# Splitting the last projection store by batch pair, and cutting and placing the softmax inverse sums in two column halves

A Trainium2 kernel in raw Bass, reviewed for correctness before it was run.

## The reference

~~~python
import numpy as np
import jax
import jax.numpy as jnp
def _softmax(x, axis=-1):
    return jax.nn.softmax(x, axis=axis)
def _gelu(x):
    return jax.nn.gelu(x, approximate=True)
def _silu(x):
    return jax.nn.silu(x)
def _sigmoid(x):
    return jax.nn.sigmoid(x)
def _layernorm(x, axis=-1, eps=1e-05):
    m = jnp.mean(x, axis=axis, keepdims=True)
    v = jnp.var(x, axis=axis, keepdims=True)
    return (x - m) / jnp.sqrt(v + eps)
def _scatter_add(tgt, idx, src, axis=0):
    return tgt.at[idx].add(src)
def _segment_sum(src, seg, n):
    return jax.ops.segment_sum(src, seg, n)
kernel_name = 'mk_audio_tower_d1_tok_audfeat512_r4_f575de'
def setup_inputs(seed: int=0):
    np.random.seed(seed)
    _w = jnp.asarray
    def _rec_inputs():
        import jax
        import jax.numpy as jnp
        _rk = jax.random.key(seed)
        x = -0.000124254 + 0.999853 * jax.random.normal(jax.random.fold_in(_rk, 1), (64, 256, 128), jnp.float32)
        return x
    x = _rec_inputs()
    def _L0_tok_setup():
        import jax, jax.numpy as jnp
        import numpy as np
        CONTEXT = 5
        DILATION = 1
        IN_DIM = 128
        OUT_DIM = 128
        EPS = 1e-05
        def _tdnn(x, W, b, gamma, beta):
            K = W.reshape(OUT_DIM, CONTEXT, IN_DIM).transpose(1, 2, 0)
            y = jax.lax.conv_general_dilated(x, K, window_strides=(1,), padding='VALID', rhs_dilation=(DILATION,), dimension_numbers=('NWC', 'WIO', 'NWC')) + b
            mean = jnp.mean(y, axis=(0, 1))
            var = jnp.mean(jnp.square(y - mean), axis=(0, 1))
            y = (y - mean) * (gamma * jax.lax.rsqrt(var + EPS)) + beta
            return jax.nn.relu(y)
        key = jax.random.key(seed)
        k1, k2, k3, k4, k5 = jax.random.split(key, 5)
        x = jax.random.normal(k1, (64, 250, IN_DIM), dtype=jnp.float32)
        fan_in = IN_DIM * CONTEXT
        bound = 1.0 / np.sqrt(fan_in)
        W = jax.random.uniform(k2, (OUT_DIM, fan_in), minval=-bound, maxval=bound, dtype=jnp.float32)
        b = jax.random.uniform(k3, (OUT_DIM,), minval=-bound, maxval=bound, dtype=jnp.float32)
        gamma = jnp.ones((OUT_DIM,), dtype=jnp.float32)
        beta = jnp.zeros((OUT_DIM,), dtype=jnp.float32)
        return {'x': x, 'W': W, 'b': b, 'gamma': gamma, 'beta': beta}
    _L0_tok_all = _L0_tok_setup()
    _L0_tok_in = {k: v for k, v in _L0_tok_all.items() if k in ('W', 'b', 'gamma', 'beta')}
    del _L0_tok_all
    def _L0_attn_setup():
        import jax, jax.numpy as jnp
        import numpy as np
        H_HEADS = 8
        HIDDEN = 128
        D_K = HIDDEN // H_HEADS
        def rel_shift(x):
            B, H, T, P = x.shape
            x = jnp.pad(x, ((0, 0), (0, 0), (0, 0), (1, 0)))
            x = x.reshape(B, H, P + 1, T)[:, :, 1:, :]
            return x.reshape(B, H, T, P)
        key = jax.random.key(seed)
        ks = jax.random.split(key, 16)
        B, T = (4, 256)
        P = 2 * T - 1
        s = 0.02
        inp = {'x': jax.random.normal(ks[0], (B, T, HIDDEN), dtype=jnp.float32), 'pos_emb': jax.random.normal(ks[1], (1, P, HIDDEN), dtype=jnp.float32), 'Wq': jax.random.normal(ks[2], (HIDDEN, HIDDEN), dtype=jnp.float32) * s, 'bq': jnp.zeros((HIDDEN,), dtype=jnp.float32), 'Wk': jax.random.normal(ks[3], (HIDDEN, HIDDEN), dtype=jnp.float32) * s, 'bk': jnp.zeros((HIDDEN,), dtype=jnp.float32), 'Wv': jax.random.normal(ks[4], (HIDDEN, HIDDEN), dtype=jnp.float32) * s, 'bv': jnp.zeros((HIDDEN,), dtype=jnp.float32), 'Wp': jax.random.normal(ks[5], (HIDDEN, HIDDEN), dtype=jnp.float32) * s, 'bp': jnp.zeros((HIDDEN,), dtype=jnp.float32), 'Wo': jax.random.normal(ks[6], (HIDDEN, HIDDEN), dtype=jnp.float32) * s, 'bo': jnp.zeros((HIDDEN,), dtype=jnp.float32), 'pos_bias_u': jax.random.normal(ks[7], (H_HEADS, D_K), dtype=jnp.float32) * s, 'pos_bias_v': jax.random.normal(ks[8], (H_HEADS, D_K), dtype=jnp.float32) * s}
        return inp
    _L0_attn_all = _L0_attn_setup()
    _L0_attn_in = {k: v for k, v in _L0_attn_all.items() if k in ('pos_emb', 'Wq', 'bq', 'Wk', 'bk', 'Wv', 'bv', 'Wp', 'bp', 'Wo', 'bo', 'pos_bias_u', 'pos_bias_v')}
    del _L0_attn_all
    def _L0_ffn_setup():
        import jax, jax.numpy as jnp
        import numpy as np
        MARK_AX, OP_ADD, OP_SUB = (0, 1, 2)
        ALU_LO, ALU_HI = (16, 32)
        AX_CARRY_LO, AX_CARRY_HI = (48, 64)
        OPCODE_BASE = 80
        OUTPUT_LO, OUTPUT_HI, CARRY = (128, 144, 160)
        NIB_A, NIB_B, OP_START = (0, 1, 10)
        RESULT, CARRY_OUT = (100, 101)
        GE_POS, GE_DIM = (8, 160)
        OPC_ADD, OPC_SUB = (25, 26)
        B, S, D = (8, 1024, 128)
        def _decode_nibble(x, base):
            return jnp.argmax(x[..., base:base + 16] > 0.5, axis=-1).astype(x.dtype)
        def _pipeline(h, W, b):
            for i in range(3):
                h = jnp.einsum('bspd,od->bspo', h, W[i]) + b[i]
                if i < 2:
                    h = jax.nn.relu(h)
            return h
        key = jax.random.key(seed)
        kx, k1, k2, k3, k4 = jax.random.split(key, 5)
        x_bd = jax.random.uniform(kx, (B, S, D), dtype=jnp.float32)
        Wa = jax.random.normal(k1, (3, GE_DIM, GE_DIM), dtype=jnp.float32) * 0.05
        ba = jax.random.normal(k2, (3, GE_DIM), dtype=jnp.float32) * 0.05
        Ws = jax.random.normal(k3, (3, GE_DIM, GE_DIM), dtype=jnp.float32) * 0.05
        bs = jax.random.normal(k4, (3, GE_DIM), dtype=jnp.float32) * 0.05
        return {'x_bd': x_bd, 'Wa': Wa, 'ba': ba, 'Ws': Ws, 'bs': bs}
    _L0_ffn_all = _L0_ffn_setup()
    _L0_ffn_in = {k: v for k, v in _L0_ffn_all.items() if k in ('Wa', 'ba', 'Ws', 'bs')}
    del _L0_ffn_all
    return {'x': x, 'L0_tok_W': _L0_tok_in['W'], 'L0_tok_b': _L0_tok_in['b'], 'L0_tok_gamma': _L0_tok_in['gamma'], 'L0_tok_beta': _L0_tok_in['beta'], 'L0_attn_pos_emb': _L0_attn_in['pos_emb'], 'L0_attn_Wq': _L0_attn_in['Wq'], 'L0_attn_bq': _L0_attn_in['bq'], 'L0_attn_Wk': _L0_attn_in['Wk'], 'L0_attn_bk': _L0_attn_in['bk'], 'L0_attn_Wv': _L0_attn_in['Wv'], 'L0_attn_bv': _L0_attn_in['bv'], 'L0_attn_Wp': _L0_attn_in['Wp'], 'L0_attn_bp': _L0_attn_in['bp'], 'L0_attn_Wo': _L0_attn_in['Wo'], 'L0_attn_bo': _L0_attn_in['bo'], 'L0_attn_pos_bias_u': _L0_attn_in['pos_bias_u'], 'L0_attn_pos_bias_v': _L0_attn_in['pos_bias_v'], 'L0_ffn_Wa': _L0_ffn_in['Wa'], 'L0_ffn_ba': _L0_ffn_in['ba'], 'L0_ffn_Ws': _L0_ffn_in['Ws'], 'L0_ffn_bs': _L0_ffn_in['bs']}
def reference(x, L0_tok_W, L0_tok_b, L0_tok_gamma, L0_tok_beta, L0_attn_pos_emb, L0_attn_Wq, L0_attn_bq, L0_attn_Wk, L0_attn_bk, L0_attn_Wv, L0_attn_bv, L0_attn_Wp, L0_attn_bp, L0_attn_Wo, L0_attn_bo, L0_attn_pos_bias_u, L0_attn_pos_bias_v, L0_ffn_Wa, L0_ffn_ba, L0_ffn_Ws, L0_ffn_bs):
    import jax
    import jax.numpy as jnp
    def _L0_tok_ref(x, W, b, gamma, beta):
        import jax, jax.numpy as jnp
        import numpy as np
        CONTEXT = 5
        DILATION = 1
        IN_DIM = 128
        OUT_DIM = 128
        EPS = 1e-05
        def _tdnn(x, W, b, gamma, beta):
            K = W.reshape(OUT_DIM, CONTEXT, IN_DIM).transpose(1, 2, 0)
            y = jax.lax.conv_general_dilated(x, K, window_strides=(1,), padding='VALID', rhs_dilation=(DILATION,), dimension_numbers=('NWC', 'WIO', 'NWC')) + b
            mean = jnp.mean(y, axis=(0, 1))
            var = jnp.mean(jnp.square(y - mean), axis=(0, 1))
            y = (y - mean) * (gamma * jax.lax.rsqrt(var + EPS)) + beta
            return jax.nn.relu(y)
        return _tdnn(x, W, b, gamma, beta)
    def _L0_attn_ref(x, pos_emb, Wq, bq, Wk, bk, Wv, bv, Wp, bp, Wo, bo, pos_bias_u, pos_bias_v):
        import jax, jax.numpy as jnp
        import numpy as np
        H_HEADS = 8
        HIDDEN = 128
        D_K = HIDDEN // H_HEADS
        def rel_shift(x):
            B, H, T, P = x.shape
            x = jnp.pad(x, ((0, 0), (0, 0), (0, 0), (1, 0)))
            x = x.reshape(B, H, P + 1, T)[:, :, 1:, :]
            return x.reshape(B, H, T, P)
        B, T, _ = x.shape
        Hh, d = (H_HEADS, D_K)
        scale = 1.0 / jnp.sqrt(jnp.asarray(d, dtype=x.dtype))
        q = (x @ Wq + bq).reshape(B, T, Hh, d)
        k = (x @ Wk + bk).reshape(B, T, Hh, d).transpose(0, 2, 1, 3)
        v = (x @ Wv + bv).reshape(B, T, Hh, d).transpose(0, 2, 1, 3)
        P = pos_emb.shape[1]
        p = (pos_emb @ Wp + bp).reshape(pos_emb.shape[0], P, Hh, d).transpose(0, 2, 1, 3)
        q_u = (q + pos_bias_u).transpose(0, 2, 1, 3)
        q_v = (q + pos_bias_v).transpose(0, 2, 1, 3)
        matrix_bd = jnp.matmul(q_v, p.transpose(0, 1, 3, 2))
        matrix_bd = rel_shift(matrix_bd)[:, :, :, :T] * scale
        scores = jnp.matmul(q_u, k.transpose(0, 1, 3, 2)) * scale + matrix_bd
        attn = jax.nn.softmax(scores.astype(jnp.float32), axis=-1).astype(x.dtype)
        out = jnp.matmul(attn, v)
        out = out.transpose(0, 2, 1, 3).reshape(B, T, Hh * d)
        return out @ Wo + bo
    def _L0_ffn_ref(x_bd, Wa, ba, Ws, bs):
        import jax, jax.numpy as jnp
        import numpy as np
        MARK_AX, OP_ADD, OP_SUB = (0, 1, 2)
        ALU_LO, ALU_HI = (16, 32)
        AX_CARRY_LO, AX_CARRY_HI = (48, 64)
        OPCODE_BASE = 80
        OUTPUT_LO, OUTPUT_HI, CARRY = (128, 144, 160)
        NIB_A, NIB_B, OP_START = (0, 1, 10)
        RESULT, CARRY_OUT = (100, 101)
        GE_POS, GE_DIM = (8, 160)
        OPC_ADD, OPC_SUB = (25, 26)
        B, S, D = (8, 1024, 128)
        def _decode_nibble(x, base):
            return jnp.argmax(x[..., base:base + 16] > 0.5, axis=-1).astype(x.dtype)
        def _pipeline(h, W, b):
            for i in range(3):
                h = jnp.einsum('bspd,od->bspo', h, W[i]) + b[i]
                if i < 2:
                    h = jax.nn.relu(h)
            return h
        x = x_bd
        Bsz, seq, _ = x.shape
        x_ge = jnp.zeros((Bsz, seq, GE_POS, GE_DIM), dtype=x.dtype)
        x_ge = x_ge.at[..., 0, NIB_A].set(_decode_nibble(x, ALU_LO))
        x_ge = x_ge.at[..., 1, NIB_A].set(_decode_nibble(x, ALU_HI))
        x_ge = x_ge.at[..., 0, NIB_B].set(_decode_nibble(x, AX_CARRY_LO))
        x_ge = x_ge.at[..., 1, NIB_B].set(_decode_nibble(x, AX_CARRY_HI))
        x_ge = x_ge.at[..., :, OP_START + OPC_ADD].set(x[..., OPCODE_BASE + OPC_ADD][..., None])
        x_ge = x_ge.at[..., :, OP_START + OPC_SUB].set(x[..., OPCODE_BASE + OPC_SUB][..., None])
        mark = x[..., MARK_AX] > 0.5
        m_add = mark & (x[..., OP_ADD] > 0.5)
        m_sub = mark & ~(x[..., OP_ADD] > 0.5) & (x[..., OP_SUB] > 0.5)
        active = (m_add | m_sub).astype(x.dtype)
        y_add = _pipeline(x_ge, Wa, ba)
        y_sub = _pipeline(x_ge, Ws, bs)
        y = jnp.where(m_add[..., None, None], y_add, jnp.where(m_sub[..., None, None], y_sub, x_ge))
        res_lo = jnp.clip(jnp.round(y[..., 0, RESULT]), 0, 15).astype(jnp.int32)
        res_hi = jnp.clip(jnp.round(y[..., 1, RESULT]), 0, 15).astype(jnp.int32)
        oh_lo = jax.nn.one_hot(res_lo, 16, dtype=x.dtype) * active[..., None]
        oh_hi = jax.nn.one_hot(res_hi, 16, dtype=x.dtype) * active[..., None]
        carry = (jnp.round(y[..., 1, CARRY_OUT]) > 0.5).astype(x.dtype) * active
        out = x
        out = out.at[..., OUTPUT_LO:OUTPUT_LO + 16].add(2.0 * oh_lo)
        out = out.at[..., OUTPUT_HI:OUTPUT_HI + 16].add(2.0 * oh_hi)
        out = out.at[..., CARRY].add(carry)
        return out
    h = _L0_tok_ref(x, L0_tok_W, L0_tok_b, L0_tok_gamma, L0_tok_beta)
    h = h + _L0_attn_ref(_layernorm(h, axis=-1), L0_attn_pos_emb, L0_attn_Wq, L0_attn_bq, L0_attn_Wk, L0_attn_bk, L0_attn_Wv, L0_attn_bv, L0_attn_Wp, L0_attn_bp, L0_attn_Wo, L0_attn_bo, L0_attn_pos_bias_u, L0_attn_pos_bias_v)
    h = h + _L0_ffn_ref(_layernorm(h, axis=-1), L0_ffn_Wa, L0_ffn_ba, L0_ffn_Ws, L0_ffn_bs)
    return h
_drawn_inputs = setup_inputs
def setup_inputs(seed=0):
    import zlib
    import numpy as np
    out = dict(_drawn_inputs(seed))
    spreads = {'L0_tok_gamma': (1.0, 0.2),
     'L0_tok_beta': (0.0, 0.1),
     'L0_attn_bq': (0.0, 0.8),
     'L0_attn_bk': (0.0, 2.0),
     'L0_attn_bv': (0.0, 0.1),
     'L0_attn_bp': (0.0, 2.0),
     'L0_attn_bo': (0.0, 0.1)}
    factors = {'L0_tok_b': 64.0,
     'L0_attn_pos_emb': 8.0,
     'L0_attn_Wq': 8.0,
     'L0_attn_Wk': 8.0,
     'L0_attn_Wv': 4.528,
     'L0_attn_Wp': 8.0,
     'L0_attn_pos_bias_u': 25.029,
     'L0_attn_pos_bias_v': 8.0}
    for name, (base, spread) in spreads.items():
        noise = np.random.default_rng([zlib.crc32(name.encode()), seed]).standard_normal(out[name].shape)
        drawn = base * np.exp(spread * noise) if base else spread * noise
        out[name] = jnp.asarray(drawn.astype(out[name].dtype))
    for name, factor in factors.items():
        out[name] = (out[name] * factor).astype(out[name].dtype)
    return out
~~~

## The kernel before

This version passed the check below.

Parts that the change does not touch are left out, as marked.

~~~python
import concourse.bass as bass
from concourse import mybir
from concourse.alu_op_type import AluOpType as ALU
from contextlib import ExitStack
F32 = mybir.dt.float32
BF16 = mybir.dt.bfloat16
ACT = mybir.ActivationFunctionType
AX_X = mybir.AxisListType.X
PARTS = 128
QUERY_GROUPS, QUERY_SLOTS = (2, 0, 1, 0), (0, 1, 1, 2, 2, 3)
KEY_GROUPS, KEY_SLOTS = (0, 0, 1, 2), (0, 1, 2, 1, 2, 3)
GROUPS, SLOTS = len(QUERY_GROUPS), len(QUERY_SLOTS)
KEY_PART = tuple(KEY_GROUPS[g] for g in KEY_SLOTS)
EPS = 1e-5
def wait(engine, semaphore, value):
    if not (isinstance(value, int) and value <= 0):
        engine.wait_ge(semaphore, value)
def dram(ap, offset, pattern):
    return bass.AP(tensor=ap.tensor, offset=offset, ap=pattern)
class Shapes:
    def __init__(self, x, conv_w, pos_emb, pos_bias_u):
        self.B, self.S, self.D = x.shape
# ... lines 23 to 37 left out
def build(nc, x, tok_w, tok_b, tok_gamma, tok_beta, pos_emb, wq, bq, wk, bk, wv, bv, wp, bp, wo, bo, bias_u, bias_v,
          out):
    s = Shapes(x, tok_w, pos_emb, bias_u)
    scratch = {
        "q": nc.dram_tensor("scratch_q", [GROUPS * PARTS, s.ROW], BF16, kind="Internal").ap(),
        "k": nc.dram_tensor("scratch_k", [GROUPS * PARTS, s.ROW], BF16, kind="Internal").ap(),
        "p": nc.dram_tensor("scratch_p", [s.H * s.PROWS, s.PW], BF16, kind="Internal").ap(),
        "v": nc.dram_tensor("scratch_v", [s.H * PARTS, s.B * 2 * s.VW], F32, kind="Internal").ap(),
        "h": nc.dram_tensor("scratch_h", [2 * s.TT, s.B * s.D], F32, kind="Internal").ap(),
        "o": nc.dram_tensor("scratch_o", [s.H * 2 * s.B // 16 * PARTS, 4 * s.TT], F32, kind="Internal").ap(),
    }
    with ExitStack() as ctx:
        ident = ctx.enter_context(nc.sbuf_tensor("ident", [PARTS, PARTS], F32))
        ones = ctx.enter_context(nc.sbuf_tensor("ones", [PARTS, PARTS], F32))
        eps = ctx.enter_context(nc.sbuf_tensor("eps", [PARTS, 1], F32))
        zeros = ctx.enter_context(nc.sbuf_tensor("zeros", [PARTS, 1], F32))
        with ExitStack() as early:
            y = early.enter_context(nc.sbuf_tensor("y", [PARTS, s.ROW], F32))
            norm = early.enter_context(nc.sbuf_tensor("norm", [PARTS, 8], F32))
            w_qkv = early.enter_context(nc.sbuf_tensor("w_qkv", [PARTS, 3, s.D], F32))
            biases = early.enter_context(nc.sbuf_tensor("biases", [PARTS, 8], F32))
            bv_stack = early.enter_context(nc.sbuf_tensor("bv_stack", [3, 4 * s.D], BF16))
            ones_bf = early.enter_context(nc.sbuf_tensor("ones_bf", [3, PARTS], BF16))
# ... lines 61 to 65 left out
def opener(nc, ctx):
    def sb(name, shape, dt=F32):
        return ctx.enter_context(nc.sbuf_tensor(name, shape, dt))
    def ps(name, shape=(PARTS, 512), dt=F32):
        return ctx.enter_context(nc.psum_tensor(name, list(shape), dt))
    def sem(name):
        return ctx.enter_context(nc.semaphore(name))
    return sb, ps, sem
def conv_block(nc, s, x, tok_w, tok_b, tok_gamma, tok_beta, pos_emb, wq, bq, wk, bk, wv, bv, wp, bp, bias_u, bias_v,
               w_qkv, biases, bv_stack, ones_bf, ident, ones, eps, zeros, y, norm, scratch):
    U = 4
    STEPS = s.PAIRS // U
    NT = 2 * s.T
    with ExitStack() as ctx:
# ... lines 80 to 135 left out
        def _(sp):
# ... lines 137 to 165 left out
            for slot in range(SLOTS):
                sp.dma_start(dram(scratch["p"], s.PW * s.DK * slot,
                                  [[s.PW * s.PROWS, s.H], [s.PW, s.DK], [1, s.PW]]),
                             pos_parts[:, KEY_PART[slot], :]).then_inc(tables_stored, 16)
            for part in range(3):
                sp.dma_start(dram(scratch["p"], s.PW * (SLOTS * s.DK + part), [[s.PW * s.PROWS, s.H], [1, s.PW]]),
# ... lines 172 to 175 left out
        def _(pool):
# ... lines 177 to 186 left out
            nc.gpsimd.affine_select(out=head_mask[:, :], in_=head_mask[:, :], compare_op=ALU.is_ge, fill=0.0, base=0,
                                    pattern=[[-s.DK, s.H]], channel_multiplier=1).then_inc(mask_set, 1)
            pool.wait_ge(mask_set, 2)
            nc.gpsimd.affine_select(out=head_mask[:, :], in_=head_mask[:, :], compare_op=ALU.is_ge, fill=0.0,
# ... lines 191 to 280 left out
        def _(dve):
            dve.wait_ge(weights_loaded, 160)
            nc.vector.tensor_scalar(biases[:, 5:6], biases[:, 0:1], biases[:, 3:4], s.SCALE, ALU.add, ALU.mult).then_inc(setup, 1)
            nc.vector.tensor_scalar(biases[:, 6:7], biases[:, 4:5], biases[:, 3:4], s.SCALE, ALU.subtract, ALU.mult)\
              .then_inc(setup, 1)
            nc.vector.memset(pos_f[:, s.P:s.PW], 0.0).then_inc(setup, 1)
# ... lines 287 to 295 left out
            done = 6
            for full, left, part, cut in ((bv_row, bv_row, bv_parts, bias_cut), (c_f, c_f, c_parts, pos_cut),
                                          (pos_f, pos_r, pos_parts, pos_cut)):
                nc.vector.tensor_copy(part[:, 0, :], full[:, :]).then_inc(setup, 1)
                dve.wait_ge(setup, done + 1)
                nc.vector.tensor_tensor(left[:, :], full[:, :], part[:, 0, :], ALU.subtract).then_inc(setup, 1)
                dve.wait_ge(setup, done + 2)
                nc.vector.tensor_copy(part[:, 1, :], left[:, :]).then_inc(setup, 1)
                dve.wait_ge(setup, done + 3)
                nc.vector.tensor_tensor(part[:, 2, :], left[:, :], part[:, 1, :], ALU.subtract).then_inc(cut, 1)
                done += 3
            with dve.Fori(0, s.PAIRS) as n:
                dve.wait_ge(y_copied, n + 1)
                nc.vector.bn_stats(stats[:, bass.ds(n, 1), :].rearrange("p a b -> p (a b)"),
                                   y[:, bass.ds(NT * n, NT)]).then_inc(stats_done, 1)
            dve.wait_ge(stats_done, s.PAIRS)
            nc.vector.bn_aggr(mv[:, 0:2], stats[:, :, :].rearrange("p a b -> p (a b)")).then_inc(moments_ready, 1)
            dve.wait_ge(std_ready, 1)
            nc.vector.reciprocal(mv[:, 4:5], mv[:, 2:3]).then_inc(norm_step, 1)
            dve.wait_ge(norm_step, 1)
            dve.wait_ge(vec_loaded, 48)
# ... lines 317 to 319 left out
            dve.wait_ge(norm_step, 3)
            nc.vector.tensor_tensor(norm[:, 1:2], vec[:, 2:3], mv[:, 3:4], ALU.subtract)
def project_block(nc, s, w_qkv, biases, bv_stack, ones_bf, ident, eps, zeros, y, norm, scratch):
    U = 4
    STEPS = s.PAIRS // U
    NT = 2 * s.T
    GB = 2 * U
    with ExitStack() as ctx:
        sb, ps, sem = opener(nc, ctx)
        h_t = sb("h_t", [PARTS, 2, NT])
        h_sb = sb("h_sb", [s.TT, U, 4, s.D])
        xn = sb("xn", [s.TT, 2, 4, s.D])
        xn_t = sb("xn_t", [PARTS, 2, NT])
        stats = sb("stats2", [s.TT, U, 4, 6])
        mv = sb("mv2", [s.TT, U, 4, 2])
        std = sb("std", [s.TT, U, 4])
        rstd = sb("rstd", [s.TT, U, 4])
        q_f = sb("q_f", [PARTS, 2, NT])
        k_f = sb("k_f", [PARTS, 2, NT])
        q_parts = sb("q_parts", [PARTS, 2, 3, 2, GB * s.TT], BF16)
        k_parts = sb("k_parts", [PARTS, 2, 3, GB * s.T], BF16)
        v_sb = sb("v_sb", [PARTS, 2, s.H, GB, 2, s.VW])
        h_p = [ps(f"h_p{i}") for i in range(2)]
        xn_p = [ps(f"xn_p{i}") for i in range(2)]
# ... lines 344 to 358 left out
        v_projected = sem("v_projected")
        q_biased = sem("q_biased")
        k_biased = sem("k_biased")
        v_copied = sem("v_copied")
        q_step = sem("q_step")
        k_step = sem("k_step")
        q_stored = sem("q_stored")
        kv_stored = sem("kv_stored")
        KV_STORES = GROUPS + 1
        block = ctx.enter_context(nc.Block())
        @block.sync
        def _(sp):
            def store_h(u, k):
                n = U * k + u
                sp.wait_ge(h_copied, n + 1)
                sp.dma_start(dram(scratch["h"], 2 * s.D * n,
                                  [[s.B * s.D, s.TT], [s.TT * s.B * s.D, 2], [1, 2 * s.D]]),
                             h_sb[:, u, :, :].rearrange("p (a b) c -> p a (b c)", a=2)).then_inc(h_stored[u], 16)
            def store_group(count):
                b0, slot = GB * (count - 1), bass.ds((count - 1) % 2, 1)
                sp.wait_ge(q_step, 4 * U * count)
                wait(sp, q_stored, 16 * 2 * GROUPS * count - 16 * 2 * GROUPS)
                for group, part in enumerate(QUERY_GROUPS):
                    for tile in range(2):
                        at = s.ROW * s.DK * group + s.B * s.TT * tile + b0 * s.TT
                        sp.dma_start(dram(scratch["q"], at,
                                          [[s.ROW * s.DK * GROUPS, s.H], [s.ROW, s.DK], [1, GB * s.TT]]),
                                     q_parts[:, slot, part, tile, :].rearrange("p s t -> p (s t)"))\
                          .then_inc(q_stored, 16)
                sp.wait_ge(k_step, 3 * U * count)
                wait(sp, kv_stored, 16 * KV_STORES * count - 16 * KV_STORES)
                for group, part in enumerate(KEY_GROUPS):
                    sp.dma_start(dram(scratch["k"], s.ROW * s.DK * group + b0 * s.T,
                                      [[s.ROW * s.DK * GROUPS, s.H], [s.ROW, s.DK], [1, GB * s.T]]),
                                 k_parts[:, slot, part, :].rearrange("p s t -> p (s t)")).then_inc(kv_stored, 16)
                sp.wait_ge(v_copied, 2 * U * count)
                sp.dma_start(dram(scratch["v"], b0 * 2 * s.VW,
                                  [[s.B * 2 * s.VW, PARTS], [PARTS * s.B * 2 * s.VW, s.H], [1, GB * 2 * s.VW]]),
                             v_sb[:, slot, :, :, :, :].rearrange("p s h b j c -> p (s h) (b j c)"))\
                  .then_inc(kv_stored, 16)
            def step(k):
                for u in range(U):
                    store_h(u, k)
                if not (isinstance(k, int) and k < 2):
                    store_group(k)
            step(0)
            step(1)
            store_group(1)
            with sp.Fori(2, STEPS) as k:
                step(k)
            store_group(STEPS)
            for u in range(U):
                sp.wait_ge(h_stored[u], 16 * STEPS)
            sp.wait_ge(q_stored, 16 * 2 * GROUPS * STEPS)
            sp.wait_ge(kv_stored, 16 * KV_STORES * STEPS)
        @block.gpsimd
        def _(pool):
            nc.gpsimd.memset(v_sb[:, :, :, :, :, :], 0.0).then_inc(pool_set, 1)
            pool.wait_ge(pool_set, 1)
            nc.gpsimd.memset(v_sb[:, :, :, :, :, s.DK:s.VW], 1.0).then_inc(pool_set, 1)
            pool.wait_ge(pool_set, 2)
            def cut_keys(u, k):
                n = U * k + u
                pool.wait_ge(k_biased, n + 1)
                left, zero = k_f[:, u % 2, :], zeros[:, :].to_broadcast([PARTS, NT])
                part = [k_parts[:, bass.ds(k % 2, 1), j, NT * u:NT * (u + 1)].rearrange("p s t -> p (s t)")
                        for j in range(3)]
                nc.gpsimd.tensor_tensor(left, left, part[0], ALU.subtract).then_inc(k_step, 1)
                pool.wait_ge(k_step, 3 * n + 1)
                nc.gpsimd.tensor_tensor(part[1], left, zero, ALU.add).then_inc(k_step, 1)
                pool.wait_ge(k_step, 3 * n + 2)
                nc.gpsimd.tensor_tensor(part[2], left, part[1], ALU.subtract).then_inc(k_step, 1)
            for u in range(U):
                cut_keys(u, 0)
# ... lines 433 to 436 left out
        def _(pe):
# ... lines 438 to 456 left out
            def project(u, n):
                pe.wait_ge(xn_copied, n + 1)
                wait(pe, q_biased, n)
                wait(pe, k_biased, n)
                nc.tensor.matmul(q_p[:, 0:NT], w_qkv[:, 0, :], xn_t[:, u % 2, :], start=True, stop=True)
                nc.tensor.matmul(k_p[:, 0:NT], w_qkv[:, 1, :], xn_t[:, u % 2, :], start=True, stop=True)\
                  .then_inc(qk_projected, 1)
                wait(pe, v_copied, 2 * (n - 1))
                bank = v_p[u % 2]
                nc.tensor.matmul(bank[:, :], ones_bf[:, :], bv_stack[:, :], start=True, stop=False, skip_group_check=True)
                for b in range(2):
                    for j, keys in enumerate((s.J0, s.J1)):
                        c = PARTS * (2 * b + j)
                        lhs = xn_t[:, u % 2, s.T * b + PARTS * j:s.T * b + PARTS * j + keys]
# ... lines 471 to 473 left out
            def step(k):
                for u in range(U):
                    n = U * k + u
                    turn_h(u, n)
                    if not (isinstance(k, int) and n < 2):
                        turn_xn((u - 2) % U, n - 2)
                    if not (isinstance(k, int) and n < 3):
                        project((u - 3) % U, n - 3)
            step(0)
# ... lines 483 to 490 left out
        def _(act):
            def make_h(u, n):
                wait(act, h_turned, n - 1)
                nc.scalar.activation(h_t[:, u % 2, :], y[:, bass.ds(NT * n, NT)], ACT.Relu, bias=norm[:, 1:2],
                                     scale=norm[:, 0:1]).then_inc(h_ready, 1)
            def copy_h(u, k):
# ... lines 497 to 506 left out
            def copy_xn(u, n):
                act.wait_ge(xn_turned, n + 1)
                wait(act, v_projected, n - 1)
                nc.scalar.activation(xn_t[:, u % 2, :], xn_p[u % 2][:, 0:NT], ACT.Copy).then_inc(xn_copied, 1)
            def copy_qkv(u, k):
                n = U * k + u
                act.wait_ge(qk_projected, n + 1)
                wait(act, q_step, 4 * (n - 1))
                nc.scalar.activation(q_f[:, u % 2, :], q_p[:, 0:NT], ACT.Identity, bias=biases[:, 5:6], scale=s.SCALE)\
                  .then_inc(q_biased, 1)
                wait(act, k_step, 3 * (n - 1))
                slot = bass.ds(k % 2, 1)
                if u == 0:
                    wait(act, kv_stored, 16 * KV_STORES * (k - 1))
                nc.scalar.activation(k_parts[:, slot, 0, NT * u:NT * (u + 1)].rearrange("p s t -> p (s t)"),
                                     k_p[:, 0:NT], ACT.Identity, bias=biases[:, 1:2])
# ... lines 523 to 528 left out
                for j, keys in enumerate((s.J0, s.J1)):
                    nc.scalar.activation(v_sb[0:keys, slot, :, 2 * u:2 * u + 2, j, 0:s.DK]
                                         .rearrange("p s h b d -> p (s h) b d"), src[0:keys, j, :, :, :], ACT.Copy)\
                      .then_inc(v_copied, 1)
            def step(k, last=False):
                for u in range(U):
# ... lines 535 to 557 left out
        def _(dve):
# ... lines 559 to 563 left out
            def invert(u, n):
                dve.wait_ge(std_ready, n + 1)
                nc.vector.reciprocal(rstd[:, u, :], std[:, u, :]).then_inc(rstd_ready, 1)
            def moments(u):
                for a in range(4):
# ... lines 569 to 577 left out
            def cut_queries(u, k):
                n = U * k + u
                dve.wait_ge(q_biased, n + 1)
                if u == 0:
                    wait(dve, q_stored, 16 * 2 * GROUPS * (k - 1))
                left = q_f[:, u % 2, :].rearrange("p (b a t) -> p b a t", b=2, a=2)
                part = [q_parts[:, bass.ds(k % 2, 1), j, :, 2 * s.TT * u:2 * s.TT * (u + 1)]
                        .rearrange("p s a (b t) -> p (s b) a t", b=2) for j in range(3)]
                nc.vector.tensor_copy(part[0], left).then_inc(q_step, 1)
                dve.wait_ge(q_step, 4 * n + 1)
                nc.vector.tensor_tensor(left, left, part[0], ALU.subtract).then_inc(q_step, 1)
                dve.wait_ge(q_step, 4 * n + 2)
                nc.vector.tensor_copy(part[1], left).then_inc(q_step, 1)
                dve.wait_ge(q_step, 4 * n + 3)
                nc.vector.tensor_tensor(part[2], left, part[1], ALU.subtract).then_inc(q_step, 1)
            def step(k):
                for u in range(U):
# ... lines 595 to 613 left out
def attend_block(nc, s, ident, scratch):
    UNITS = 2 * s.H
    ITERS = 4
    G = UNITS * ITERS
    IB = s.B // ITERS
    NP = IB // 2
    HALF = IB // 2
    QUAD = IB // 4
    CT = 7
    CHUNKS = s.QT // CT
    CN = CT * s.B
    STACK = SLOTS * s.DK
    CROWS = s.PROWS
    CYCLE = 2 * ITERS
    WINDOWS = 4
    WW = s.QT - 1 + PARTS
    EW = 256
    AHEAD = ITERS + 1
    HEADS = (G - 1 - AHEAD) // CYCLE
    BESIDE = (((ITERS, 6),), ((ITERS, 7), (ITERS, 8)),
              ((AHEAD, 0),), ((AHEAD, 1),), ((AHEAD, 2),), ((AHEAD, 3),), ((AHEAD, 4),), ((AHEAD, 5),))
    BEFORE = 6
    EARLY = ITERS * CHUNKS + BEFORE
    assert CHUNKS == 9 and NP == len(BESIDE)
    with ExitStack() as ctx:
# ... lines 639 to 676 left out
        o_stored = sem("o_stored")
        def wait_copied(engine, q):
            if isinstance(q, int) and q < EARLY:
                engine.wait_ge((bd_copied, bd_copied_dve)[q % 2], q // 2 + 1)
            else:
                engine.wait_ge(bd_copied, q + 1 - EARLY // 2)
        def chunk_place(j, c):
            first = (j // 2) % 2 * s.QT + CT * c
# ... lines 685 to 687 left out
        def window_rows(i):
            head, quarter, tile = i // CYCLE, (i // 2) % 4, i % 2
            first = PARTS * tile + s.T - s.QT - s.QT * quarter
            return dram(scratch["p"], head * CROWS * s.PW + first, [[s.PW, CROWS], [1, WW]])
        def query_rows(head, first, columns):
            group = s.DK * s.ROW
            return dram(scratch["q"], head * GROUPS * group + first, [[group, 3], [s.ROW, 2 * s.DK], [1, columns]])
        def key_rows(head, first, columns):
            group = s.DK * s.ROW
            return dram(scratch["k"], head * GROUPS * group + first, [[group, 2], [s.ROW, 3 * s.DK], [1, columns]])
        block = ctx.enter_context(nc.Block())
        @block.sync
        def _(sp):
            def load_position_scores(g, quarter):
# ... lines 702 to 705 left out
                sp.dma_start(bd_in[:, quarter, :, :, :].rearrange("p b j t -> p (b j t)"),
                             bd_t[:, bass.ds(unit % 2, 1), bass.ds(b0, QUAD), :, :].rearrange("p a b j t -> p (a b j t)"))\
                  .then_inc(bd_loaded[quarter], 16)
            def load_queries_keys(g, half):
                unit, head = g // ITERS, g // (2 * ITERS)
                b0 = (g % ITERS) * IB + half * HALF
                wait(sp, s_ready, NP * (g - 1) + NP // 2 * (half + 1))
                sp.dma_start(q_in[:, half, :, :].rearrange("p b t -> p (b t)"),
                             query_rows(head, ((unit % 2) * s.B + b0) * s.TT, HALF * s.TT))\
                  .then_inc(qk_loaded[half], 16)
                sp.dma_start(k_in[:, half, :, :].rearrange("p b t -> p (b t)"),
                             key_rows(head, b0 * s.T, HALF * s.T))\
                  .then_inc(qk_loaded[half], 16)
            def load_values(g, half):
                head = g // (2 * ITERS)
                b0 = (g % ITERS) * IB + half * HALF
                wait(sp, o_ready, NP // 2 * (g - 1) + NP // 4 * (half + 1))
                sp.dma_start(v_in[:, half, :, :, :].rearrange("p b j c -> p (b j c)"),
                             dram(scratch["v"], head * PARTS * s.B * 2 * s.VW + b0 * 2 * s.VW,
                                  [[s.B * 2 * s.VW, PARTS], [1, HALF * 2 * s.VW]])).then_inc(v_loaded[half], 16)
            def store_o(g):
                sp.wait_ge(o_copied, g + 1)
# ... lines 728 to 746 left out
            wait_copied(sp, EARLY - 2)
            def step(g, first=False, last=False):
                if not last:
                    load_position_scores(g + 1, 0)
# ... lines 751 to 767 left out
        def _(pool):
            PART = s.B // ITERS
# ... lines 770 to 790 left out
        def _(pe):
# ... lines 792 to 808 left out
            def scores(g, p):
                half, quarter = p // (NP // 2), p // (NP // 4)
                if p % (NP // 2) == 0:
                    pe.wait_ge(qk_loaded[half], 32 * (g + 1))
                if p % (NP // 4) == 0:
                    pe.wait_ge(bd_loaded[quarter], 16 * (g + 1))
# ... lines 815 to 835 left out
            def values(n, g, p, j):
                half = p // (NP // 2)
                if j == 0:
                    if p % (NP // 2) == 0:
                        pe.wait_ge(v_loaded[half], 16 * (g + 1))
                    if p == 0:
                        wait(pe, o_copied, g)
# ... lines 843 to 849 left out
                if j == 1:
                    last.then_inc(o_ready, 1)
            def step(g, j, more, first=False):
                for p in range(NP):
                    scores(g, p)
# ... lines 855 to 920 left out
        def _(dve):
# ... lines 922 to 926 left out
            def copy_weights(n, g, p):
                dve.wait_ge(e_turned, n + 1)
                if not (isinstance(n, int) and n < 4):
                    dve.wait_ge(o_ready, (NP // 2) * g + p // 2 - 1)
                nc.vector.tensor_copy(e_t[:, p % 4, :], e_p[p % 2][:, 0:2 * s.T]).then_inc(e_copied, 1)
            def copy_o(g):
                dve.wait_ge(o_ready, NP // 2 * (g + 1))
                wait(dve, o_stored, 16 * g)
                nc.vector.tensor_copy(o_sb[:, :, :].rearrange("p m t -> p (m t)"), o_p[:, 0:s.TT * IB // 4])\
                  .then_inc(o_copied, 1)
            def step(g, first=False):
                for p in range(NP):
                    maxima(NP * g + p, p)
                    if p == 2 and not first:
                        copy_o(g - 1)
                    if not (first and p < 1):
                        copy_weights(NP * g + p - 1, g if p else g - 1, (p - 1) % NP)
            nc.vector.memset(ones_row[:, :], 1.0).then_inc(ones_set, 1)
            nc.vector.memset(e_sb[:, :, :, s.T:EW], 0.0).then_inc(const_set, 1)
            nc.vector.memset(o_p[:, :], 0.0).then_inc(o_cleared, 1)
            for q in range(1, EARLY, 2):
                dve.wait_ge(bd_ready, q + 1)
                nc.vector.tensor_copy(chunk_place(q // CHUNKS, q % CHUNKS), chunk_made(q % CHUNKS))\
                  .then_inc(bd_copied_dve, 1)
            step(0, first=True)
            step(1)
            with dve.Fori(2, G) as g:
# ... lines 954 to 956 left out
def finish_block(nc, s, wo, bo, ident, ones, eps, zeros, scratch, out):
    U = 4
    QUARTERS = 4
    STEPS = 2 * QUARTERS
    N = STEPS * U
    TILES = 4
    NT = TILES * s.TT
    with ExitStack() as ctx:
# ... lines 965 to 969 left out
        ones_bf = sb("ones_bf4", [3, PARTS], BF16)
        o_in = sb("o_in", [PARTS, U, NT])
        sums = sb("sums", [PARTS, 2 * NT])
        inverse_parts = sb("inverse_parts", [PARTS, 3, 2 * NT], BF16)
        inverse = sb("inverse", [3 * s.H, STEPS, U * NT], BF16)
        spread_part = sb("spread_part", [s.H, PARTS], BF16)
        spread = sb("spread", [3 * s.H, PARTS], BF16)
        h_in = sb("h_in", [s.TT, U, TILES * s.D])
        o_n = sb("o_n", [PARTS, U, NT])
        r_sb = sb("r_sb", [s.TT, U, TILES, s.D])
        z_sb = sb("z_sb", [s.TT, U, TILES, s.D])
        out_sb = sb("out_sb", [s.TT, U, TILES, s.D])
        stats = sb("stats4", [s.TT, U, TILES, 6])
        mv = sb("mv4", [s.TT, U, TILES, 2])
        std = sb("std4", [s.TT, U, TILES])
        shift = sb("shift4", [s.TT, U, TILES])
        scale = sb("scale4", [s.TT, U, TILES])
        a_p = [ps(f"a_p{i}") for i in range(U)]
        inverse_p = [ps(f"inverse_p{i}") for i in range(U)]
        w_loaded = sem("w_loaded4")
        sums_loaded = sem("sums_loaded")
        sums_step = sem("sums_step")
        inverse_cut = sem("inverse_cut")
        inverse_placed = sem("inverse_placed")
        spread_ready = sem("spread_ready")
        spread_placed = sem("spread_placed")
        setup = sem("setup4")
        bias_cut = sem("bias_cut4")
        bias_stacked = sem("bias_stacked4")
        o_loaded = [sem(f"o_loaded{u}") for u in range(U)]
        h_loaded = [sem(f"h_loaded{u}") for u in range(U)]
        inverse_ready = sem("inverse_ready")
        o_normed = sem("o_normed")
        attention_ready = sem("attention_ready")
        r_ready = sem("r_ready")
        stats_done = sem("stats_done4")
        moments_ready = sem("moments_ready4")
        std_ready = sem("std_ready4")
        scale_ready = sem("scale_ready")
        coefficients_ready = sem("coefficients_ready")
        z_ready = sem("z_ready")
        out_ready = sem("out_ready")
        out_stored = [sem(f"out_stored{u}") for u in range(U)]
        def place_inverse(engine, half):
            for part in range(3):
                engine.wait_ge(inverse_cut, part + 1)
                engine.dma_start(inverse[s.H * part:s.H * (part + 1), :, 2 * NT * half:2 * NT * (half + 1)],
                                 inverse_parts[64 * half:64 * half + 64, part, :]).then_inc(inverse_placed, 16)
        block = ctx.enter_context(nc.Block())
        @block.sync
        def _(sp):
            row = 4 * s.TT
            iteration = PARTS * row
            for half in range(2):
                sp.dma_start(sums[64 * half:64 * half + 64, :].rearrange("p (b t) -> p b t", b=2),
                             dram(scratch["o"], (64 * half + s.DK) * row, [[iteration, 64], [32 * row, 2], [1, row]]))\
                  .then_inc(sums_loaded, 16)
            sp.dma_start(bo_row[0:1, :].rearrange("p (a c) -> p a c", a=TILES),
                         dram(bo, 0, [[s.D, 1], [0, TILES], [1, s.D]])).then_inc(w_loaded, 16)
            sp.dma_start(wo_sb[:, :], wo).then_inc(w_loaded, 16)
            def load(k, u):
                n = U * k + u
                wait(sp, o_normed, n - U + 1)
                sp.dma_start(o_in[:, u, :],
                             dram(scratch["o"], k * iteration + 32 * u * row,
                                  [[STEPS * iteration, s.H], [row, s.DK], [1, row]])).then_inc(o_loaded[u], 16)
                wait(sp, r_ready, n - U + 1)
                sp.dma_start(h_in[:, u, :].rearrange("p (m c) -> p m c", m=TILES),
# ... lines 1038 to 1054 left out
        def _(pool):
            def add(k, u):
                n = U * k + u
                pool.wait_ge(z_ready, n + 1)
                wait(pool, out_stored[u], 16 * k)
                nc.gpsimd.tensor_tensor(out_sb[:, u, :, :], r_sb[:, u, :, :], z_sb[:, u, :, :], ALU.add)\
                  .then_inc(out_ready, 1)
            for u in range(U):
                add(0, u)
            with pool.Fori(1, STEPS) as k:
                for u in range(U):
                    add(k, u)
        @block.tensor
        def _(pe):
            pe.wait_ge(w_loaded, 32)
            pe.wait_ge(bias_stacked, 48)
            pe.wait_ge(setup, 1)
            pe.wait_ge(spread_placed, 48)
            pe.wait_ge(inverse_placed, 96)
            def spread_inverse(k, u):
                wait(pe, o_normed, U * k + u - U + 1)
                nc.tensor.matmul(inverse_p[u][:, 0:NT], spread[:, :], inverse[:, k, NT * u:NT * u + NT],
                                 start=True, stop=True).then_inc(inverse_ready, 1)
            def project(k, u):
                n = U * k + u
                pe.wait_ge(o_normed, n + 1)
                wait(pe, r_ready, n - U + 1)
                bank = a_p[u]
                nc.tensor.matmul(bank[0:s.TT, :], ones_bf[:, 0:s.TT], bo_stack[:, :], start=True, stop=False,
                                 skip_group_check=True)
                for m in range(TILES):
                    last = nc.tensor.matmul(bank[0:s.TT, s.D * m:s.D * m + s.D], o_n[:, u, s.TT * m:s.TT * m + s.TT],
                                            wo_sb[:, :], start=False, stop=True, skip_group_check=True)
                last.then_inc(attention_ready, 1)
            def step(k, last=False):
                for u in range(U):
                    if not (last and u >= U - 2):
                        spread_inverse(k if u < 2 else k + 1, (u + 2) % U)
                    project(k, u)
# ... lines 1094 to 1100 left out
        def _(act):
# ... lines 1102 to 1118 left out
            def step(k):
                for u in range(U):
                    n = U * k + u
                    deviation(n, u)
                    if not (isinstance(k, int) and u < 2):
                        normed(n - 2, (u - 2) % U)
                    if not (isinstance(k, int) and u < 3):
                        store(k if u >= 3 else k - 1, (u - 3) % U)
            place_inverse(act, 1)
# ... lines 1128 to 1135 left out
            for u in range(U):
                act.wait_ge(out_stored[u], 16 * STEPS)
        @block.vector
        def _(dve):
            nc.vector.memset(ones_bf[:, :], 1.0).then_inc(setup, 1)
            nc.vector.tensor_copy(spread_part[:, :].rearrange("p (h v) -> p h v", h=s.H),
                                  ident[0:s.H, 0:s.H].unsqueeze(2).to_broadcast([s.H, s.H, s.DK]))\
              .then_inc(spread_ready, 1)
            dve.wait_ge(w_loaded, 32)
            nc.vector.tensor_copy(bo_parts[:, 0, :], bo_row[:, :]).then_inc(setup, 1)
            dve.wait_ge(setup, 2)
            nc.vector.tensor_tensor(bo_row[:, :], bo_row[:, :], bo_parts[:, 0, :], ALU.subtract).then_inc(setup, 1)
            dve.wait_ge(setup, 3)
            nc.vector.tensor_copy(bo_parts[:, 1, :], bo_row[:, :]).then_inc(setup, 1)
            dve.wait_ge(setup, 4)
            nc.vector.tensor_tensor(bo_parts[:, 2, :], bo_row[:, :], bo_parts[:, 1, :], ALU.subtract)\
              .then_inc(bias_cut, 1)
            dve.wait_ge(sums_loaded, 32)
            nc.vector.reciprocal(sums[:, :], sums[:, :]).then_inc(sums_step, 1)
            dve.wait_ge(sums_step, 1)
            nc.vector.tensor_copy(inverse_parts[:, 0, :], sums[:, :]).then_inc(inverse_cut, 1)
            dve.wait_ge(inverse_cut, 1)
            nc.vector.tensor_tensor(sums[:, :], sums[:, :], inverse_parts[:, 0, :], ALU.subtract).then_inc(sums_step, 1)
            dve.wait_ge(sums_step, 2)
            nc.vector.tensor_copy(inverse_parts[:, 1, :], sums[:, :]).then_inc(inverse_cut, 1)
            dve.wait_ge(inverse_cut, 2)
            nc.vector.tensor_tensor(inverse_parts[:, 2, :], sums[:, :], inverse_parts[:, 1, :], ALU.subtract)\
              .then_inc(inverse_cut, 1)
            def divide(k, u):
                n = U * k + u
                dve.wait_ge(inverse_ready, n + 1)
                dve.wait_ge(o_loaded[u], 16 * (k + 1))
                wait(dve, attention_ready, n - U + 1)
                nc.vector.tensor_tensor(o_n[:, u, :], o_in[:, u, :], inverse_p[u][:, 0:NT], ALU.mult)\
                  .then_inc(o_normed, 1)
            def residual(k, u):
                n = U * k + u
                dve.wait_ge(attention_ready, n + 1)
                dve.wait_ge(h_loaded[u], 16 * (k + 1))
                wait(dve, out_ready, n - U + 1)
                nc.vector.tensor_tensor(r_sb[:, u, :, :].rearrange("p b c -> p (b c)"), a_p[u][0:s.TT, :],
                                        h_in[:, u, :], ALU.add).then_inc(r_ready, 1)
                dve.wait_ge(r_ready, n + 1)
                for b in range(TILES):
                    last = nc.vector.bn_stats(stats[:, u, b, :], r_sb[:, u, b, :])
                last.then_inc(stats_done, 1)
# ... lines 1182 to 1185 left out
            def invert(n, u):
                dve.wait_ge(std_ready, n + 1)
                nc.vector.reciprocal(scale[:, u, :], std[:, u, :]).then_inc(scale_ready, 1)
            def shift_of(n, u):
                dve.wait_ge(scale_ready, n + 1)
                nc.vector.scalar_tensor_tensor(shift[:, u, :], mv[:, u, :, 0], -1.0, scale[:, u, :], ALU.mult,
                                               ALU.mult).then_inc(coefficients_ready, 1)
            def step(k, last=False):
                for u in range(U):
                    n = U * k + u
                    if not (last and u == U - 1):
                        divide(k if u < U - 1 else k + 1, (u + 1) % U)
                    residual(k, u)
                    dve.wait_ge(stats_done, n + 1)
                    if isinstance(k, int) and n < 1:
                        moments(u)
                    else:
# ... lines 1203 to 1212 left out
_INS = ["x", "L0_tok_W", "L0_tok_b", "L0_tok_gamma", "L0_tok_beta", "L0_attn_pos_emb", "L0_attn_Wq", "L0_attn_bq",
        "L0_attn_Wk", "L0_attn_bk", "L0_attn_Wv", "L0_attn_bv", "L0_attn_Wp", "L0_attn_bp", "L0_attn_Wo",
        "L0_attn_bo", "L0_attn_pos_bias_u", "L0_attn_pos_bias_v"]
def kernel(**inputs):
# ... lines 1217 to 1222 left out
    for name in _INS:
        a = _np.ascontiguousarray(inputs[name])
        arrays[f"in_{name}"] = a
        args.append(nc.dram_tensor(f"in_{name}", a.shape, _mybir.dt.from_np(a.dtype), kind="ExternalInput").ap())
    batches, steps, channels = inputs["x"].shape
    frames = steps - inputs["L0_tok_W"].shape[1] // channels + 1
    out = nc.dram_tensor("out_0", (batches, frames, channels), _mybir.dt.float32, kind="ExternalOutput").ap()
# ... lines 1230 to 1233 left out
~~~

## The change

The change shortens two serial stretches at block boundaries. In `project_block`, the last group's query, key and value stores go out one batch pair at a time, so each pair leaves SBUF as soon as its bf16 parts are cut. In `finish_block`, the reciprocals of the softmax sums are computed, cut into three bf16 parts and placed in two column halves, each with its own semaphores. The PE can then start spreading the first half while the second is still being prepared.

~~~diff
--- before.py
+++ after.py
@@ -373,29 +373,35 @@
                 sp.wait_ge(h_copied, n + 1)
                 sp.dma_start(dram(scratch["h"], 2 * s.D * n,
                                   [[s.B * s.D, s.TT], [s.TT * s.B * s.D, 2], [1, 2 * s.D]]),
                              h_sb[:, u, :, :].rearrange("p (a b) c -> p a (b c)", a=2)).then_inc(h_stored[u], 16)
-            def store_group(count):
-                b0, slot = GB * (count - 1), bass.ds((count - 1) % 2, 1)
-                sp.wait_ge(q_step, 4 * U * count)
-                wait(sp, q_stored, 16 * 2 * GROUPS * count - 16 * 2 * GROUPS)
-                for group, part in enumerate(QUERY_GROUPS):
+            def store_group(count, part=0, parts=1):
+                slot, batches = bass.ds((count - 1) % 2, 1), GB // parts
+                first = batches * part
+                b0 = GB * (count - 1) + first
+                pairs = U * (count - 1) + U // parts * (part + 1)
+                sp.wait_ge(q_step, 4 * pairs)
+                if part == 0:
+                    wait(sp, q_stored, 16 * 2 * GROUPS * count - 16 * 2 * GROUPS)
+                for group, cut in enumerate(QUERY_GROUPS):
                     for tile in range(2):
                         at = s.ROW * s.DK * group + s.B * s.TT * tile + b0 * s.TT
                         sp.dma_start(dram(scratch["q"], at,
-                                          [[s.ROW * s.DK * GROUPS, s.H], [s.ROW, s.DK], [1, GB * s.TT]]),
-                                     q_parts[:, slot, part, tile, :].rearrange("p s t -> p (s t)"))\
-                          .then_inc(q_stored, 16)
-                sp.wait_ge(k_step, 3 * U * count)
-                wait(sp, kv_stored, 16 * KV_STORES * count - 16 * KV_STORES)
-                for group, part in enumerate(KEY_GROUPS):
+                                          [[s.ROW * s.DK * GROUPS, s.H], [s.ROW, s.DK], [1, batches * s.TT]]),
+                                     q_parts[:, slot, cut, tile, first * s.TT:(first + batches) * s.TT]
+                                     .rearrange("p s t -> p (s t)")).then_inc(q_stored, 16)
+                sp.wait_ge(k_step, 3 * pairs)
+                if part == 0:
+                    wait(sp, kv_stored, 16 * KV_STORES * count - 16 * KV_STORES)
+                for group, cut in enumerate(KEY_GROUPS):
                     sp.dma_start(dram(scratch["k"], s.ROW * s.DK * group + b0 * s.T,
-                                      [[s.ROW * s.DK * GROUPS, s.H], [s.ROW, s.DK], [1, GB * s.T]]),
-                                 k_parts[:, slot, part, :].rearrange("p s t -> p (s t)")).then_inc(kv_stored, 16)
-                sp.wait_ge(v_copied, 2 * U * count)
+                                      [[s.ROW * s.DK * GROUPS, s.H], [s.ROW, s.DK], [1, batches * s.T]]),
+                                 k_parts[:, slot, cut, first * s.T:(first + batches) * s.T]
+                                 .rearrange("p s t -> p (s t)")).then_inc(kv_stored, 16)
+                sp.wait_ge(v_copied, 2 * pairs)
                 sp.dma_start(dram(scratch["v"], b0 * 2 * s.VW,
-                                  [[s.B * 2 * s.VW, PARTS], [PARTS * s.B * 2 * s.VW, s.H], [1, GB * 2 * s.VW]]),
-                             v_sb[:, slot, :, :, :, :].rearrange("p s h b j c -> p (s h) (b j c)"))\
+                                  [[s.B * 2 * s.VW, PARTS], [PARTS * s.B * 2 * s.VW, s.H], [1, batches * 2 * s.VW]]),
+                             v_sb[:, slot, :, first:first + batches, :, :].rearrange("p s h b j c -> p (s h) (b j c)"))\
                   .then_inc(kv_stored, 16)
             def step(k):
                 for u in range(U):
                     store_h(u, k)
@@ -405,13 +411,14 @@
             step(1)
             store_group(1)
             with sp.Fori(2, STEPS) as k:
                 step(k)
-            store_group(STEPS)
+            for part in range(U):
+                store_group(STEPS, part, U)
             for u in range(U):
                 sp.wait_ge(h_stored[u], 16 * STEPS)
-            sp.wait_ge(q_stored, 16 * 2 * GROUPS * STEPS)
-            sp.wait_ge(kv_stored, 16 * KV_STORES * STEPS)
+            sp.wait_ge(q_stored, 16 * 2 * GROUPS * (STEPS - 1 + U))
+            sp.wait_ge(kv_stored, 16 * KV_STORES * (STEPS - 1 + U))
         @block.gpsimd
         def _(pool):
             nc.gpsimd.memset(v_sb[:, :, :, :, :, :], 0.0).then_inc(pool_set, 1)
             pool.wait_ge(pool_set, 1)
@@ -988,10 +995,10 @@
         inverse_p = [ps(f"inverse_p{i}") for i in range(U)]
         w_loaded = sem("w_loaded4")
         sums_loaded = sem("sums_loaded")
         sums_step = sem("sums_step")
-        inverse_cut = sem("inverse_cut")
-        inverse_placed = sem("inverse_placed")
+        inverse_cut = [sem(f"inverse_cut{i}") for i in range(2)]
+        inverse_placed = [sem(f"inverse_placed{i}") for i in range(2)]
         spread_ready = sem("spread_ready")
         spread_placed = sem("spread_placed")
         setup = sem("setup4")
         bias_cut = sem("bias_cut4")
@@ -1010,12 +1017,15 @@
         z_ready = sem("z_ready")
         out_ready = sem("out_ready")
         out_stored = [sem(f"out_stored{u}") for u in range(U)]
         def place_inverse(engine, half):
-            for part in range(3):
-                engine.wait_ge(inverse_cut, part + 1)
-                engine.dma_start(inverse[s.H * part:s.H * (part + 1), :, 2 * NT * half:2 * NT * (half + 1)],
-                                 inverse_parts[64 * half:64 * half + 64, part, :]).then_inc(inverse_placed, 16)
+            for odd in range(2):
+                for part in range(3):
+                    engine.wait_ge(inverse_cut[odd], part + 1)
+                    u = 2 * half + odd
+                    engine.dma_start(inverse[s.H * part:s.H * (part + 1), :, NT * u:NT * (u + 1)],
+                                     inverse_parts[64 * half:64 * half + 64, part, NT * odd:NT * (odd + 1)])\
+                          .then_inc(inverse_placed[odd], 16)
         block = ctx.enter_context(nc.Block())
         @block.sync
         def _(sp):
             row = 4 * s.TT
@@ -1069,10 +1079,11 @@
             pe.wait_ge(w_loaded, 32)
             pe.wait_ge(bias_stacked, 48)
             pe.wait_ge(setup, 1)
             pe.wait_ge(spread_placed, 48)
-            pe.wait_ge(inverse_placed, 96)
             def spread_inverse(k, u):
+                if isinstance(k, int) and k == 0 and u < 2:
+                    pe.wait_ge(inverse_placed[u], 96)
                 wait(pe, o_normed, U * k + u - U + 1)
                 nc.tensor.matmul(inverse_p[u][:, 0:NT], spread[:, :], inverse[:, k, NT * u:NT * u + NT],
                                  start=True, stop=True).then_inc(inverse_ready, 1)
             def project(k, u):
@@ -1150,18 +1161,20 @@
             dve.wait_ge(setup, 4)
             nc.vector.tensor_tensor(bo_parts[:, 2, :], bo_row[:, :], bo_parts[:, 1, :], ALU.subtract)\
               .then_inc(bias_cut, 1)
             dve.wait_ge(sums_loaded, 32)
-            nc.vector.reciprocal(sums[:, :], sums[:, :]).then_inc(sums_step, 1)
-            dve.wait_ge(sums_step, 1)
-            nc.vector.tensor_copy(inverse_parts[:, 0, :], sums[:, :]).then_inc(inverse_cut, 1)
-            dve.wait_ge(inverse_cut, 1)
-            nc.vector.tensor_tensor(sums[:, :], sums[:, :], inverse_parts[:, 0, :], ALU.subtract).then_inc(sums_step, 1)
-            dve.wait_ge(sums_step, 2)
-            nc.vector.tensor_copy(inverse_parts[:, 1, :], sums[:, :]).then_inc(inverse_cut, 1)
-            dve.wait_ge(inverse_cut, 2)
-            nc.vector.tensor_tensor(inverse_parts[:, 2, :], sums[:, :], inverse_parts[:, 1, :], ALU.subtract)\
-              .then_inc(inverse_cut, 1)
+            for odd in range(2):
+                left = sums[:, NT * odd:NT * (odd + 1)]
+                parts = [inverse_parts[:, part, NT * odd:NT * (odd + 1)] for part in range(3)]
+                nc.vector.reciprocal(left, left).then_inc(sums_step, 1)
+                dve.wait_ge(sums_step, 2 * odd + 1)
+                nc.vector.tensor_copy(parts[0], left).then_inc(inverse_cut[odd], 1)
+                dve.wait_ge(inverse_cut[odd], 1)
+                nc.vector.tensor_tensor(left, left, parts[0], ALU.subtract).then_inc(sums_step, 1)
+                dve.wait_ge(sums_step, 2 * odd + 2)
+                nc.vector.tensor_copy(parts[1], left).then_inc(inverse_cut[odd], 1)
+                dve.wait_ge(inverse_cut[odd], 2)
+                nc.vector.tensor_tensor(parts[2], left, parts[1], ALU.subtract).then_inc(inverse_cut[odd], 1)
             def divide(k, u):
                 n = U * k + u
                 dve.wait_ge(inverse_ready, n + 1)
                 dve.wait_ge(o_loaded[u], 16 * (k + 1))
~~~

## The check

The check is the build for the chip, then a run in the instruction-level simulator with its race detector on. The run must end, and the outputs must be finite and agree with the reference within bounds. The ways it can end:

A. it passes
B. a data race: two accesses to the same memory (SBUF, PSUM or DRAM) that nothing orders, a PSUM bank conflict among them
C. a semaphore race: a wait that different increments can meet, or an increment or clear that is not ordered with a wait and can change what the wait sees
D. deadlock or hang: instructions wait on each other for ever, whether the build finds the cycle, the simulator stops, or the run times out
E. NaN or inf turns up in an output or on the way
F. wrong values: finite, but they differ from the reference by more than the check allows
G. a read of memory that was never written or still holds another tile's data, or an access out of bounds
H. the build refuses the kernel: no space, an operand or instruction that the hardware rules do not allow, or a check of the builder such as low-precision accumulation
I. the chip stops the program with an error

## The review, before the run

Sizes: B = 64, T = 252, TT = 126, U = 4, GB = 8, STEPS = 8 (32 pairs), GROUPS = 4, KV_STORES = 5. In `finish_block`, NT = 504.

**Default `store_group(count)`.** `batches` = 8, `first` = 0 and `pairs` = 4(count-1)+4 = 4·count. Every wait, offset and slice equals the old one. The inner loop variable is now `cut`, so the `part` parameter is not overwritten before `if part == 0` is read for the keys.

**Split `store_group(8, part, 4)`.**
- `batches` = 2, `first` = 2·part, `pairs` = 29 + part.
- DVE writes pair u of `q_parts` at `2 * s.TT * u`, and the store reads from `first * s.TT` = 252·part. These match.
- ACT and Pool write `k_parts` at `NT * u` = 504u, and the store reads from `first * s.T` = 504·part.
- ACT writes `v_sb` batches `2 * u:2 * u + 2`, and the store takes `first:first + batches`.
- DRAM offsets use b0 = 56 + 2·part. Inner counts are 252, 504 and 4·VW, equal on both sides.
- Merging the size-1 slot dimension over a sliced column range is a form `cut_keys` already uses.

**Ordering of the split store.** Each pair gives `q_step` 4 increments, `k_step` 3 and `v_copied` 2. Waits of 4, 3 and 2 times `pairs` therefore mean that pair has finished. `k_parts` part 0 comes from ACT, and Pool waits on `k_biased` before raising `k_step`. Waits at pair boundaries on these counters already exist in ACT and PE.

**Slot sharing in the last step.** Writers fill pair u+1 of slot 1 while DMAs read pair u. The bytes are disjoint but strided among each other. The previous version already had SP and ACT write interleaved column ranges of `inverse` with nothing ordering them, so these strided disjoint accesses are likely accepted too. No later step rewrites slot 1.

**Store semaphores.** Part 0 still waits for q_stored ≥ 16·8·7 = 896 and kv_stored ≥ 16·5·7 = 560. DVE's last reuse wait is 768 and ACT's is 480. SP meets each value before issuing group 7's stores on the same counter, so later increments cannot stand in for earlier ones. The final counts are (7+4)·8·16 = 1408 and (7+4)·5·16 = 880, exactly the increments issued. Nothing waits on a partial value between parts; the Trainium skill's "DMA: Bandwidth & Descriptors" says a partial count does not tell which bytes have landed.

**Deadlock in the project block.** DVE, ACT and Pool need only groups 1 to 6 stored to finish step 7. SP has issued groups 1 to 6 before step 7's h stores, so there is no cycle.

**Cutting the inverse.** `sums_step` runs 1, 2 for the first half and 3, 4 for the second, matching `2 * odd + 1` and `2 * odd + 2`. Each `inverse_cut[odd]` gets three DVE increments. Every read on DVE of a value it has just written is preceded by a wait. The two halves use columns 0:504 and 504:1008, so a DMA reading one half does not meet DVE writing the other.

**Placing.** `sums` column block b holds row group 2·half + b, and `u = 2 * half + odd` agrees. The destination is 8×8×504 and the source 64×504, in the same element order as before.

**PE gate, the place that deserves the least trust.** Each `inverse_placed[odd]` receives 3 DMAs from SP and 3 from ACT: 6·16 = 96. `inverse_placed[0]` covers u = 0 and 2, and `[1]` covers u = 1 and 3, for all eight k. `step(k)` issues (k,2), (k,3), (k+1,0), (k+1,1), so (0,0) and (0,1) must come from a prologue with integer k. That prologue is not shown, but the pipeline cannot work without it. Both waits then precede every other read. The matmul for (0,0) reads columns 0:504 while second-half DMAs write columns 504:1008 and 1512:2016.

**Deadlock in the finish block.** DVE cuts both halves before `divide` waits on `inverse_ready`. SP and ACT wait for the halves in the same order as DVE makes them.

**Safe.** No PSUM bank changes owner, two more semaphores are cheap, and the elementwise arithmetic is the same.

Chances: A 93%, B 2%, C 1%, D 1%, E 0.5%, F 1%, G 0.5%, H 1%, I 0%.

Forecast: A

## The result

The version passed the check.

## Which parts matter

Each of these was run through the same check:

- the change without its part at lines 385 to 397 (from `[[s.ROW * s.DK * GROUPS, s.H], [s.ROW, s.DK], [1, GB * s.TT]]),`) of the kernel before: was refused by the build ("IndexError: index 3 for dimension 2 is out of range [0, 3) for [128, 2, 3, 2, 1008]. Note bass does not support negative indexing. /   line 63, in build: project_block(nc, s, w_qkv, biases, bv_stack, ones_bf, ident, eps, zeros, y, norm, scratch) /   line 369, in project_block: @block.sync")

## Why

**The rebuilt `store_group`.** With the defaults `part=0, parts=1`, `batches` is 8, `first` is 0 and `pairs` is 4·count. Every wait, offset and slice is then what it was before. The split runs only at the end, through `store_group(STEPS, part, U)`. There `batches` is 2 and `pairs` is 29 to 32.

**What holds a split store back.** Each batch pair raises `q_step` by 4, `k_step` by 3 and `v_copied` by 2. The waits `4 * pairs`, `3 * pairs` and `2 * pairs` are therefore met only once that pair is finished. The bytes agree as well:
- Queries are written from `2 * s.TT * u`, which is 252u, and read from `first * s.TT`, which is 252·part.
- Keys are written from `NT * u` and read from `first * s.T`, which is 504 times the pair number on both sides.
- Values occupy batches 2u and 2u+1 on both sides.

Later pairs write other columns of the slot, and nothing after them reuses it. A wait for `pairs - 1` would have let a store read columns still being cut (not run).

**Parameter and loop variable.** `part` now means the batch pair, and the cut index became `cut`. The run without lines 385 to 397 shows how closely the two are tied. The loop header had become `cut`, while `q_parts[:, slot, part, tile, :]` still used the parameter. The fourth split call passes `part` = 3 into a dimension of three, and the build stopped with "index 3 for dimension 2 is out of range [0, 3)". By the same reading, a split into three or fewer parts would have stayed in range there and stored the wrong cuts (not run).

**Store totals.** Seven whole groups plus four parts make `STEPS - 1 + U` = 11 calls. That gives 1408 on `q_stored` and 880 on `kv_stored`, exactly what is issued. The old totals, 1024 and 640, would have let SP leave the block with stores outstanding (not run). In part 0, SP waits for 896 and 560 before its stores on the same counter, so groups 1 to 7 have landed by then. The last reuse waits, 768 on DVE and 480 on ACT, were already met before group 7's stores on the same counter were issued.

**Cutting the inverse.** `sums_step` runs 1, 2, 3, 4 over the two halves, and the waits are `2 * odd + 1` and `2 * odd + 2`. Each `inverse_cut[odd]` counts to 3. The halves are columns 0:504 and 504:1008, so a DMA placing one half does not touch what DVE is cutting in the other.

**Placing and reading.** `place_inverse` sends `u = 2 * half + odd`, so `inverse_placed[0]` covers u = 0 and 2, and `inverse_placed[1]` covers u = 1 and 3. Three parts from each of two engines give 96, the value the PE waits for at (0,0) and (0,1). Every later spread comes after both waits on the same engine.

One shared counter would not do for the early start. With one counter and a wait for 96, six completed DMAs from one engine alone would reach 96 while the other engine's first half was missing (not run).

**What the evidence does not settle.** The one run with a part left out concerns indexing, not ordering. The ordering rests on these counts and on the pass with the race detector on. The PE prologue and SP's call of `place_inverse` are in lines left out. Whether the change saves time was not measured.

## On a chip

The split query stores write runs of 252 bf16 values, 504 bytes, where the whole group wrote 2016, and neighbouring pairs may be in flight together. The Trainium skill's "DMA: Bandwidth & Descriptors" says that below 512 bytes the SDMA does a read-modify-write; it says this about line rate and does not say whether adjacent short writes can disturb each other, so values as well as speed remain to be checked on a chip. No chip run is shown.

## The review in hindsight

The forecast was right. Two steps decided it: checking that `pairs` reduces to 4·count in the default call and to 29 + part in the split, and counting 6·16 = 96 per `inverse_placed[odd]` together with which u each one covers.

The review noticed the rename to `cut`, but only as protection for `if part == 0`. The run with a part left out shows the other side: a slice left on `part` leaves the dimension at 3; by reading, smaller values would pick the wrong cut. The review says that every slice of the default call equals the old one, but does not spell out the cut index. It also did not say why one shared `inverse_placed` would fail, although its own 3 + 3 count holds the answer.

The place named as least trusted, the PE gate, depends on a prologue left out above. The review said so and argued that both waits precede every other read, which agrees with the pass.

## What to carry to other kernels

When a store loop is split into parts, recompute three things: the producer count that each part waits for, the reuse wait before the first part, and the final total over all calls. When a new parameter takes the name of an old loop variable, check every slice in the body; here the `q_parts` slice left on the old name was enough for the build to refuse the kernel, because its index went out of range. When two engines feed the same two halves and a reader starts on the first half early, give each half its own DMA semaphore and wait for that half's full count, since a shared count can be filled by the other half's completions.
